# A change to a kernel

A Trainium2 kernel in raw Bass. Each change is traced through the code before it is run; then its result is given, and at the end why.

## The inputs

From the reference program:

~~~python
kernel_name = 'mk_decoder_preln_d1_seqx_r8_404d3a'
~~~

The reference program's inputs, by name, type and shape:

~~~text
x: float32 [4, 256, 256]
ctx_2048: float32 [4, 256, 256]
L0_attn_w_qkv: float32 [768, 256]
L0_attn_w_o: float32 [256, 256]
L0_ffn_w1: float32 [1024, 256]
L0_ffn_b1: float32 [1024]
L0_ffn_w2: float32 [256, 1024]
L0_ffn_b2: float32 [256]
~~~

## The kernel

This version passes the check below. Parts that the changes do not touch are left out, as marked.

~~~python
from contextlib import ExitStack
import concourse.bass as bass
from concourse import mybir
ALU = mybir.AluOpType
ACT = mybir.ActivationFunctionType
AX = mybir.AxisListType
F32 = mybir.dt.float32
F32R = mybir.dt.float32r
BF16 = mybir.dt.bfloat16
P = 128
MAXROW = 96
NEG = -1.0e30
ROUND = 12582912.0
EPS_LN = 1e-5
EPS_RMS = 1e-6
EPS_Q = 1e-5
S_RING = 2
# ... lines 18 to 20 left out
        self.u, self.kind, self.b, self.c, self.heads, self.first = u, kind, b, c, heads, first
        self.end = first + heads
def plan(B):
    units, first = [], 0
    for kind, heads in (("self", 8), ("cross", 4)):
        for b in range(B):
            for c in range(2):
                units.append(Unit(len(units), kind, b, c, heads, first))
                first += heads
    n1 = 2 * B
    dense = {u: [] for u in range(-1, len(units) + 3)}
    for b in range(1, B):
        dense[2 * b - 2].append(("qkv", b))
# ... lines 34 to 50 stand in the diff
    H2 = 8
    HD2 = S // H2
    INNER = w1.shape[0]
    C = S // P
    J = INNER // P
    SCALE1 = float(HD) ** -0.5
    SCALE2 = float(HD2) ** -0.5
    HC = H // 2
    R1, R2 = HD, HD2
    assert C == 2 and D == 2 * P and 3 * R2 == MAXROW and 3 * R1 <= MAXROW
    units, dense, stack_slot = plan(B)
    NU = len(units)
    gen_of, n = {}, 0
    def count(piece):
        nonlocal n
        for i in range(GEN_USES[piece[0]]):
            gen_of[piece + (i,)] = n
            n += 1
# ... lines 69 to 74 stand in the diff
        for piece in dense[u]:
            count(piece)
    with ExitStack() as stack:
        def sb(name, shape, dt=F32):
            return stack.enter_context(nc.sbuf_tensor(name, shape, dt))
        def sem(name):
            return stack.enter_context(nc.semaphore(name))
        ps_s = stack.enter_context(nc.psum_tensor("ps_s", [P, S_RING, 512], F32))
        ps_t = stack.enter_context(nc.psum_tensor("ps_t", [P, T_RING, 512], F32))
        ps_v = stack.enter_context(nc.psum_tensor("ps_v", [P, 512], F32))
        ps_g = stack.enter_context(nc.psum_tensor("ps_g", [P, 2, 512], F32))
# ... lines 86 to 94 stand in the diff
        wo_raw = sb("wo_raw", [P, 2, D])
        wqkv_t = sb("wqkv_t", [P, 2, 3 * D])
        wo_t = sb("wo_t", [P, 2, D])
        w_raw = sb("w_raw", [P, INNER * D // P])
        w_sign = sb("w_sign", [P, INNER * D // P], BF16)
        w1_t = sb("w1_t", [P, 2, INNER], BF16)
        w2_t = sb("w2_t", [P, J, D], BF16)
        w_abs = sb("w_abs", [P, 2])
        w_mean = sb("w_mean", [P, 2])
        b1_all = sb("b1_all", [P, INNER])
        b2_all = sb("b2_all", [P, D])
        stats = sb("stats", [P, 3, B, C, 6])
        mv = sb("mv", [P, 3, B, C, 2])
        var_e = sb("var_e", [P, 3, B, C])
        rstd = sb("rstd", [P, 3, B, C])
# ... lines 110 to 114 left out
        k_hi = sb("k_hi", [P, C, S], F32R)
        k_lo = sb("k_lo", [P, C, S], F32R)
        v_pad = sb("v_pad", [P, 2, C, H, 32])
        q_st = sb("q_st", [P, 2, HC, C, S], F32R)
        k_st = sb("k_st", [P, 2, HC, C, S], F32R)
# ... lines 120 to 126 stand in the diff
        y2_lo = sb("y2_lo", [P, C, D], F32R)
        ctx_raw = sb("ctx_raw", [P, 2, C, D])
        ctx_t = sb("ctx_t", [P, B, 2, S])
        ctx_st = sb("ctx_st", [MAXROW, H2, D])
        def cross(st, b):
            return st[:, b // 2].rearrange("p (b h) c t -> p b (h c) t", b=2)[:, b % 2]
        def cross_free(eng, b):
            eng.wait_ge(s["t_full"], units[2 * (B - 2 + b // 2) + 1].end)
        y3_q = sb("y3_q", [P, C, D], BF16)
        y3_t = sb("y3_t", [P, 2, S], BF16)
        sc = sb("sc", [P, B, 16, C])
        hid = v_pad[:].rearrange("p a c h e -> p a (c h e)")
        junk = sb("junk", [P, INNER], BF16)
        h_q = w_sign[:].rearrange("p (c i) -> p c i", c=C)
        h_m = w_raw[:, 0:INNER]
        y3 = w_raw[:, INNER:INNER + C * D].rearrange("p (c f) -> p c f", c=C)
# ... lines 143 to 157 stand in the diff
            s[name] = [sem(f"{name}{b}") for b in range(B)]
        x_in = [s[f"x_in{b}"] for b in range(B)]
        row_in = [s["row_in0"], s["row_in1"]]
        gen_full = [s["gen_full0"], s["gen_full1"]]
        gen_free = [s["gen_free0"], s["gen_free1"]]
        def gen(piece, i=0):
            k = gen_of[piece + (i,)]
            return k, ps_g[:, k % 2, :]
        def wait_gen_free(eng, k):
            if k >= 2:
                eng.wait_ge(gen_free[k % 2], k // 2)
        def wait_gen_done(eng, piece, i=0):
            k = gen_of[piece + (i,)]
            eng.wait_ge(gen_free[k % 2], k // 2 + 1)
        def wait_gen_full(eng, k):
            eng.wait_ge(gen_full[k % 2], k // 2 + 1)
# ... lines 174 to 187 left out
        l_seq = {(0, b): b + 1 for b in range(B)}
# ... lines 189 to 194 left out
        def _(sp):
            def load_ctx(b):
                if b >= 2:
                    wait_gen_done(sp, ("ctx_t", b - 2))
                sp.dma_start(ctx_raw[:, b % 2], ctx[b].rearrange("(c p) n -> p c n", p=P)).then_inc(s["ctx_in"][b], 16)
                if b >= 1:
                    sp.wait_ge(s["k2_ready"], b)
                for g in range(3):
# ... lines 203 to 208 stand in the diff
                                                       ((k_hi, k_lo, k_hi), k_st, "k_stacked"))):
                    wait_gen_done(sp, ("qkv", b), 1 + i)
                    for g, part in enumerate(parts):
                        sp.dma_start(
                            st[R1 * g:R1 * (g + 1), b % 2].bitcast(F32), part[:].bitcast(F32)
                        ).then_inc(s[done][b], 16)
            def y2_store(b):
                sp.wait_ge(s["y2_hi_ready"], b + 1)
                sp.dma_start(scratch[b, 0].rearrange("(c p) f -> p c f", p=P),
                             y2_hi[:].bitcast(F32)).then_inc(s["y2_out"][b], 16)
                sp.wait_ge(s["y2_lo_ready"], b + 1)
# ... lines 220 to 227 left out
            def max_rows(un):
                wait_gen_done(sp, ("max", un.u))
                if un.kind == "self":
                    dst = q_st[MAXROW:MAXROW + 1, un.b % 2, :, un.c, :]
                else:
                    dst = cross(q_st, un.b)[MAXROW:MAXROW + 1, 4 * un.c:4 * un.c + 4, :]
                sp.dma_start(dst.bitcast(F32), neg[0:un.heads, un.u % 2].bitcast(F32)).then_inc(row_in[un.u % 2], 16)
            sp.dma_start(xs[:, 0], x[0].rearrange("(c p) f -> p c f", p=P)).then_inc(x_in[0], 16)
            sp.dma_start(wq_raw[:], w_qkv.rearrange("(o p) f -> p o f", p=P)).then_inc(s["wqkv_in"], 16)
            for b in range(1, B):
                sp.dma_start(xs[:, b], x[b].rearrange("(c p) f -> p c f", p=P)).then_inc(x_in[b], 16)
# ... lines 239 to 245 stand in the diff
            sp.dma_start(b2_all[:], bass.AP(tensor=b2.tensor, offset=b2.offset, ap=[[0, P], [1, D]])).then_inc(s["bias_in"], 16)
            for u in range(-1, NU + 3):
                for b in stack_slot.get(u, ()):
                    y2_stack(b)
                if u + 1 < NU:
                    max_rows(units[u + 1])
# ... lines 252 to 258 stand in the diff
                    if piece == "w1_t":
                        sp.wait_ge(s["sign_done"], 1)
                        sp.dma_start(w_raw[:].rearrange("p (o f) -> p o f", o=C),
                                     w2.rearrange("(o p) f -> p o f", p=P)).then_inc(s["w2_in"], 16)
                    if piece == "ffn_down":
                        for c in range(C):
                            wait_gen_done(sp, ("ffn_down", b), C + c)
                            sp.dma_start(out[b, c * P:(c + 1) * P, :], xs[:, b, c, :]).then_inc(s["out_stored"], 16)
            sp.wait_ge(s["out_stored"], 16 * B * C)
        @block.gpsimd
        def _(pool):
            steps = [0]
            def link(ins):
                steps[0] += 1
# ... lines 273 to 311 stand in the diff
                        pool.tensor_tensor(y2_lo[:], y2[:], y2_hi[:].bitcast(F32), ALU.subtract).then_inc(s["y2_lo_ready"], 1)
# ... lines 313 to 327 stand in the diff
            def link(ins):
                steps[0] += 1
                ins.then_inc(s["act_step"], 1)
                act.wait_ge(s["act_step"], steps[0])
            def weights(w, w_in, col, t_dst):
# ... lines 333 to 335 left out
                for i in range(2):
                    k, tile = gen((w, 0), i)
                    wait_gen_full(act, k)
                    act.activation(t_dst(i), tile.bitcast(BF16).rearrange("p (j o) -> p j o", j=J),
                                   ACT.Copy).then_inc(gen_free[k % 2], 1)
            def qkv(b):
                k, tile = gen(("qkv", b), 0)
                wait_gen_full(act, k)
                act.activation(x_t[:], tile.rearrange("p (f t) -> p f t", f=2), ACT.Copy).then_inc(gen_free[k % 2], 1)
                for i, (hi, stacked, ready) in enumerate(((q_hi, "q_stacked", "q_hi_ready"), (k_hi, "k_stacked", "k_hi_ready"))):
                    k, tile = gen(("qkv", b), 1 + i)
                    wait_gen_full(act, k)
                    if b >= 1:
                        act.wait_ge(s[stacked][b - 1], 48)
                    act.activation(hi[:], tile.rearrange("p (c t) -> p c t", c=C), ACT.Copy).then_inc(s[ready], 1)
                k, tile = gen(("qkv", b), 3)
                wait_gen_full(act, k)
# ... lines 353 to 359 stand in the diff
                act.activation(dst[:, :, :, 1, HD:2 * HD], src[:, :, :, 1, :], ACT.Copy).then_inc(gen_free[k % 2], 1)
            def exps(un):
                if un.u >= 2:
                    act.wait_ge(s["pv_full"], un.u - 1)
                for i in range(un.heads):
                    t = un.first + i
                    act.wait_ge(s["t_full"], t + 1)
# ... lines 367 to 376 stand in the diff
                                   accum_out=sc[:, b, 10, c:c + 1]).then_inc(s["sq_done"], 1)
                    act.wait_ge(s["sq_done"], C * b + c + 1)
            def piece_of(piece, b):
                if piece == "qkv":
                    qkv(b)
                if piece == "wo_t":
                    k, tile = gen((piece, 0))
                    wait_gen_full(act, k)
                    act.activation(wo_t[:], tile.rearrange("p (e o) -> p e o", e=2), ACT.Copy).then_inc(gen_free[k % 2], 1)
                if piece == "w1_t":
                    weights("w1_t", "w1_in", 0, lambda i: w1_t[:, i, :].rearrange("p (j o) -> p j o", j=J))
                if piece == "w2_t":
                    weights("w2_t", "w2_in", 1, lambda i: w2_t[:, :, i * P:(i + 1) * P])
                    k, tile = gen((piece, 0), 2)
                    wait_gen_full(act, k)
                    act.activation(w_mean[:], tile[:, 0:2], ACT.Copy, scale=1.0 / (INNER * D)).then_inc(gen_free[k % 2], 1)
                if piece == "ctx_t":
# ... lines 394 to 407 stand in the diff
                        act.activation(h_t[:, c], tile.bitcast(BF16).rearrange("p (j t) -> p j t", j=J),
                                       ACT.Copy).then_inc(gen_free[k % 2], 1)
            for i in range(3):
                k, tile = gen(("wqkv_t", 0), i)
                wait_gen_full(act, k)
                src = tile.rearrange("p (f o) -> p f o", f=2)
                dst = wqkv_t[:, :, i * D:(i + 1) * D]
                if i < 2:
                    for f in range(2):
                        last = act.activation(dst[:, f].rearrange("p (c d h) -> p c h d", c=C, d=HD),
                                              src[:, f].rearrange("p (c h d) -> p c h d", c=C, d=HD), ACT.Copy)
                else:
                    last = act.activation(dst, src, ACT.Copy)
# ... lines 421 to 426 stand in the diff
                    piece_of(piece, b)
        @block.vector
        def _(dve):
            steps = [0]
            def link(ins):
# ... lines 432 to 441 stand in the diff
                dve.tensor_scalar(var_e[:, l, b, :], mv[:, l, b, :, 1], EPS_LN, None, ALU.add).then_inc(s["var_ready"], 1)
            def normalise(l, b, dst):
                dve.wait_ge(s["rstd_ready"], l_seq[(l, b)])
                for c in range(C):
                    last = dve.tensor_scalar(dst[:, c, :], xs[:, b, c, :], mv[:, l, b, c, 0:1],
                                             rstd[:, l, b, c:c + 1], ALU.subtract, ALU.mult)
                return last
            def norm1(b):
                if b >= 1:
                    wait_gen_done(dve, ("qkv", b - 1))
                normalise(0, b, y1).then_inc(s["y1_ready"], 1)
            def qkv(b):
                for i, (hi, lo, stacked, ready) in enumerate((
                        (q_hi, q_lo, "q_stacked", "q_hi_ready"),
                        (k_hi, k_lo, "k_stacked", "k_hi_ready"))):
                    k, tile = gen(("qkv", b), 1 + i)
                    wait_gen_full(dve, k)
                    dve.wait_ge(s[ready], b + 1)
                    if b >= 1:
                        dve.wait_ge(s[stacked][b - 1], 48)
                    dve.tensor_tensor(lo[:], tile.rearrange("p (c t) -> p c t", c=C), hi[:].bitcast(F32),
# ... lines 463 to 480 stand in the diff
                if un.u >= 2:
# ... lines 482 to 503 stand in the diff
                if b >= 1:
                    dve.wait_ge(s["y2_out"][b - 1], 32)
                dve.tensor_copy(y2_hi[:], y2[:]).then_inc(s["y2_hi_ready"], 1)
            def hi_context(b):
# ... lines 508 to 587 stand in the diff
                        ffn_norm(b)
                    if piece == "ffn_up":
# ... lines 590 to 597 stand in the diff
                k, tile = gen(piece, i)
                wait_gen_free(pe, k)
                if idn is identb:
                    tile = tile.bitcast(BF16)
                at = 0
                for src, rows in blocks:
                    last = pe.transpose(tile[0:rows, at:at + P], src, idn[:])
                    at += P
                last.then_inc(gen_full[k % 2], 1)
            def products(piece, i, groups):
                k, tile = gen(piece, i)
                wait_gen_free(pe, k)
                for a, e, terms in groups:
                    for j, (lhs, rhs) in enumerate(terms):
                        last = pe.matmul(tile[:, a:e], lhs, rhs, start=(j == 0), stop=(j == len(terms) - 1))
                last.then_inc(gen_full[k % 2], 1)
            def qkv(b):
                pe.wait_ge(s["y1_ready"], b + 1)
                turns(("qkv", b), 0, [(y1[:, c, f * P:(f + 1) * P], P) for f in range(2) for c in range(C)])
                wait_gen_done(pe, ("qkv", b))
# ... lines 618 to 624 left out
            def scores(un, i):
                h = un.first + i
                q, k = stack_tiles(un)[i]
                if h >= S_RING:
# ... lines 629 to 639 stand in the diff
                q, k = stack_tiles(un)[i]
                if t >= T_RING:
                    pe.wait_ge(s["exp_done"], t - T_RING + 1)
# ... lines 643 to 657 stand in the diff
                        for r in range(2):
                            for n in range(2):
                                for g in range(4):
# ... lines 661 to 665 left out
                                    last = pe.matmul(ps_v[32 * g:32 * g + 32, a:o + 256], lhs, rhs,
                                                     start=(r == 0 and n == 0), stop=(r == 1 and n == 1))
                    else:
                        for n in range(2):
                            for g in range(4):
                                at = (4 * un.c + g) * 32
                                lhs = ones[:, 0:32] if den else ctx_t[:, un.b, n, at:at + 32]
                                last = pe.matmul(ps_v[32 * g:32 * g + 32, o:o + 256], lhs,
                                                 prob(un, g)[:, n * 256:(n + 1) * 256], start=(n == 0), stop=(n == 1))
                last.then_inc(s["pv_full"], 1)
            def piece_of(piece, b):
# ... lines 677 to 686 left out
                if piece == "w2_t":
                    pe.wait_ge(s["sign_done"], 2)
                    w = w_sign[:].rearrange("p (c j q) -> p c j q", c=C, j=J)
                    for c in range(C):
                        turns((piece, 0), c, [(w[:, c, j, :], P) for j in range(J)], identb)
                    products((piece, 0), 2, [(0, 2, [(ones[:], w_abs[:])])])
                if piece == "ctx_t":
                    pe.wait_ge(s["ctx_in"][b], 16)
# ... lines 695 to 713 stand in the diff
                        pe.wait_ge(s["hq_ready"], C * b + c + 1)
                        turns((piece, b), c, [(h_q[:, c, j * P:(j + 1) * P], P) for j in range(J)], identb)
                    wait_gen_done(pe, ("w2_t", 0), 1)
# ... lines 717 to 719 left out
            pe.wait_ge(s["const_ready"], 1)
# ... lines 721 to 723 left out
            wait_gen_done(pe, ("wqkv_t", 0), 2)
            qkv(0)
            for u in range(-1, NU + 3):
                un = units[u] if 0 <= u < NU else None
                nx = units[u + 1] if u + 1 < NU else None
                if nx and nx.kind == "self" and nx.c == 0:
                    pe.wait_ge(s["q_stacked"][nx.b], 48)
                    pe.wait_ge(s["k_stacked"][nx.b], 48)
                if nx and nx.kind == "cross" and nx.c == 0:
                    pe.wait_ge(s["q2_in"][nx.b], 48)
                    pe.wait_ge(s["k2_ready"], nx.b + 1)
                if un:
                    pe.wait_ge(row_in[u % 2], 16 * (u // 2 + 1))
                for i in range(8):
                    if un and i < un.heads:
# ... lines 739 to 744 stand in the diff
                    turns(("max", nx.u), 0, [(mx[:, nx.u % 2, m * step:(m + 1) * step], step) for m in range(2)])
                for piece, b in dense[u]:
                    piece_of(piece, b)
# ... lines 748 to 750 left out
def kernel(**inputs):
# ... lines 752 to 756 left out
    for name in _INS:
        a = np.ascontiguousarray(inputs[name])
        arrays[f"in_{name}"] = a
        args.append(nc.dram_tensor(f"in_{name}", a.shape, mybir.dt.from_np(a.dtype), kind="ExternalInput").ap())
# ... lines 761 to 766 left out
~~~

## The check

Each version is built for the chip and then run in the instruction-level simulator with its race detector on. The run must end, and the outputs must be finite and agree with the reference within bounds. A version can fail by a data race, a semaphore race, a deadlock, NaN or inf, wrong values, a read of memory that it has not written, or a refusal by the build. The simulator fills memory that was never written with NaN and refuses most reads of bytes that still belong to an earlier tile.

## Change 1, to the kernel above

~~~diff
--- before.py
+++ after.py
@@ -34,17 +34,19 @@
     dense[-1].append(("wo_t", 0))
     for b in range(B):
         dense[2 * b + 3].append(("proj", b))
+        dense[2 * b + 4].append(("norm2", b))
         dense[n1 - 2 + b].append(("ctx_t", b))
-        dense[n1 + 2 * b + 2].append(("ffn_norm", b))
-        dense[n1 + 2 * b + 3].append(("ffn_up", b))
-        dense[n1 + 2 * b + 4].append(("ffn_down", b))
+    for b in range(B):
+        last = n1 + 2 * b + 1
+        dense[last + 1].append(("ffn_norm", b))
+        dense[last + 2].append(("ffn_up", b))
+        dense[last + 3].append(("ffn_down", b))
     dense[1].append(("w1_t", 0))
     dense[3].append(("w2_t", 0))
-    stack_slot = {n1 - 2 + b: [b] for b in range(B - 1)}
-    stack_slot[n1 + 2] = [B - 1]
+    stack_slot = {n1 - 2: [0], n1 - 1: [1], n1 + 1: [2], n1 + 3: [3]}
     return units, dense, stack_slot
-GEN_USES = {"wqkv_t": 3, "wo_t": 1, "ctx_t": 1, "w1_t": 2, "w2_t": 3, "qkv": 4, "proj": 1,
-            "ffn_norm": 1, "ffn_up": 4, "ffn_down": 4}
+GEN_USES = {"wqkv_t": 3, "wo_t": 1, "ctx_t": 1, "w1_t": 2, "w2_t": 3, "qkv": 4, "proj": 1, "norm2": 0,
+            "ffn_norm": 0, "ffn_up": 5, "ffn_down": 4}
 def decoder(nc, x, ctx, w_qkv, w_o, w1, b1, w2, b2, out, scratch):
     B, S, D = x.shape
     H, HD = 16, D // 16
@@ -69,6 +71,10 @@
     count(("wqkv_t", 0))
     count(("qkv", 0))
     for u in range(-1, NU + 3):
+        if 0 < u <= NU:
+            for i in range(2):
+                gen_of[("den", u - 1, i)] = n
+                n += 1
         if u + 1 < NU:
             gen_of[("max", u + 1, 0)] = n
             n += 1
@@ -86,9 +92,9 @@
         xs = sb("xs", [P, B, C, D])
         ident = sb("ident", [P, P])
         identb = sb("identb", [P, P], BF16)
-        mask_s = sb("mask_s", [P, P], BF16)
-        mask_t = sb("mask_t", [P, P], BF16)
-        half = sb("half", [P, 2])
+        identr = sb("identr", [P, P], F32R)
+        mask = sb("mask", [P, C, P], F32R)
+        expo = sb("expo", [P, 2, 2])
         ones = sb("ones", [P, P])
         pair_ones = sb("pair_ones", [P, 2, 32])
         wq_raw = sb("wq_raw", [P, 6, D])
@@ -120,7 +126,8 @@
         mx = sb("mx", [P, 2, 16])
         neg = sb("neg", [HC, 2, S], F32R)
         probs = sb("probs", [P, 2, HC * 384])
-        rec = sb("rec", [P, S])
+        summed = sb("summed", [P, 2, 512])
+        rec = sb("rec", [P, C, 8])
         ret = sb("ret", [P, S])
         attn_t = sb("attn_t", [P, 2, C, S])
         y2_hi = sb("y2_hi", [P, C, D], F32R)
@@ -143,15 +150,15 @@
         y3_m = w_raw[:, INNER + C * D:INNER + 2 * C * D].rearrange("p (c f) -> p c f", c=C)
         h_t = sb("h_t", [P, C, J, P], BF16)
         names = """x2b_ready x_in0 x_in1 x_in2 x_in3 wqkv_in wo_in w1_in w2_in bias_in
-            const_ready const_step pads_ready
+            const_ready const_step pads0_ready pads1_ready mask_done sum_ready rec_ready
             gen_full0 gen_full1 gen_free0 gen_free1
-            s_full s_free t_full exp_done pv_full pv_free
+            s_full s_free t_full exp_done pv_full attended
               sign_done
             y1_ready  q_hi_ready  k_hi_ready  v_ready
              row_in0 row_in1
             var_ready rstd_ready y2_hi_ready y2_lo_ready k2_hi_ready k2_ready
-             scale1_in scale1_out  y3q_ready   gelu_done sq_done
-            scale2_in scale2_out hq_ready   out_stored
+             peak1_ready scale1_out  y3q_ready   gelu_done sq_done
+            peak2_ready scale2_out round2_done hq_ready   out_stored
             dve_step act_step pool_step""".split()
         s = {name: sem(name) for name in names}
         for name in ("q_stacked", "k_stacked", "ctx_in", "ctx_st_in", "y2_out", "q2_in"):
@@ -203,6 +210,8 @@
                     sp.dma_start(ctx_st[R2 * g:R2 * (g + 1)],
                                  ctx[b].rearrange("(h d) n -> d h n", d=R2)).then_inc(s["ctx_st_in"][b], 16)
             def restack(b):
+                if b == 1:
+                    sp.wait_ge(s["pads1_ready"], 2)
                 if b >= 2:
                     sp.wait_ge(s["t_full"], units[2 * (b - 2) + 1].end)
                 for i, (parts, st, done) in enumerate((((q_hi, q_hi, q_lo), q_st, "q_stacked"),
@@ -239,7 +248,7 @@
             sp.dma_start(wo_raw[:], w_o.rearrange("(o p) f -> p o f", p=P)).then_inc(s["wo_in"], 16)
             sp.dma_start(w_raw[:].rearrange("p (o f) -> p o f", o=J),
                          w1.rearrange("(o p) f -> p o f", p=P)).then_inc(s["w1_in"], 16)
-            sp.wait_ge(s["pads_ready"], 2)
+            sp.wait_ge(s["pads0_ready"], 2)
             restack(0)
             load_ctx(0)
             sp.dma_start(b1_all[:], bass.AP(tensor=b1.tensor, offset=b1.offset, ap=[[0, P], [1, INNER]])).then_inc(s["bias_in"], 16)
@@ -252,7 +261,7 @@
                 for piece, b in dense[u]:
                     if piece == "qkv":
                         restack(b)
-                    if piece == "proj":
+                    if piece == "norm2":
                         y2_store(b)
                     if piece == "ctx_t" and b + 1 < B:
                         load_ctx(b + 1)
@@ -273,39 +282,68 @@
                 ins.then_inc(s["pool_step"], 1)
                 pool.wait_ge(s["pool_step"], steps[0])
             pool.memset(ident[:], 0.0).then_inc(s["const_step"], 1)
-            pool.memset(half[:], -0.5)
-            pool.memset(mask_s[:], 0.0).then_inc(s["const_step"], 1)
-            pool.memset(mask_t[:], 0.0).then_inc(s["const_step"], 1)
+            pool.memset(expo[:, 0, :], -0.5)
+            pool.memset(expo[:, 1, :], -1.0)
             pool.memset(ones[:], 1.0)
             pool.memset(pair_ones[:], 0.0).then_inc(s["const_step"], 1)
-            pool.wait_ge(s["const_step"], 4)
+            pool.memset(h_m[:, 0:P], 0.0).then_inc(s["const_step"], 1)
+            pool.wait_ge(s["const_step"], 3)
             link(pool.affine_select(out=ident[:], in_=ident[:], compare_op=ALU.not_equal, fill=1.0, base=0,
-                               pattern=[[-1, P]], channel_multiplier=1))
+                                    pattern=[[-1, P]], channel_multiplier=1))
             pool.tensor_copy(identb[:], ident[:])
-            pool.affine_select(out=mask_s[:], in_=mask_s[:], compare_op=ALU.is_ge, fill=NEG, base=0,
-                               pattern=[[-1, P]], channel_multiplier=1)
-            pool.affine_select(out=mask_t[:], in_=mask_t[:], compare_op=ALU.is_ge, fill=NEG, base=0,
-                               pattern=[[1, P]], channel_multiplier=-1)
+            pool.tensor_copy(identr[:], ident[:])
+            for c in range(C):
+                pool.affine_select(out=mask[:, c, :], in_=h_m[:, 0:P], compare_op=ALU.is_ge, fill=NEG, base=0,
+                                   pattern=[[-1, P]], channel_multiplier=1)
             pool.memset(pair_ones[:, 0, 0:16], 1.0)
             pool.memset(pair_ones[:, 1, 16:32], 1.0).then_inc(s["const_ready"], 1)
+            link(pool.memset(k_st[:, 0].bitcast(F32), 0.0))
+            link(pool.memset(k_st[MAXROW:MAXROW + 1, 0].bitcast(F32), 1.0))
+            pool.sem_inc(s["pads0_ready"], 1)
             splits = [0]
             def lo_context(b):
                 pool.wait_ge(s["k2_hi_ready"], b + 1)
                 k2 = cross(k_st, b)[R2:2 * R2]
                 pool.wait_ge(s["y2_lo_ready"], splits[0])
+                pool.wait_ge(s["mask_done"], masks[0])
                 pool.tensor_tensor(k2, ctx_st[R2:2 * R2], k2.bitcast(F32), ALU.subtract).then_inc(s["k2_ready"], 1)
                 pool.wait_ge(s["k2_ready"], b + 1)
+            masks = [0]
+            def causal(un):
+                for i in range(0, un.heads, 2):
+                    pool.wait_ge(s["exp_done"], un.first + i + 2)
+                    p = probs[:, un.u % 2, i * 384:(i + 2) * 384].rearrange("p (h w) -> p h w", h=2)[:, :, 0:2 * P]
+                    p = p.rearrange("p h (c m) -> p h c m", c=C)
+                    pool.affine_select(out=p, in_=p, compare_op=ALU.is_ge, fill=0.0, base=0,
+                                       pattern=[[0, 2], [0, C], [1, P]], channel_multiplier=-1).then_inc(s["mask_done"], 1)
+                    masks[0] += 1
             def inverse_root(l, b):
                 pool.wait_ge(s["var_ready"], l_seq[(l, b)])
-                pool.tensor_tensor(rstd[:, l, b, :], var_e[:, l, b, :], half[:], ALU.pow).then_inc(s["rstd_ready"], 1)
+                pool.tensor_tensor(rstd[:, l, b, :], var_e[:, l, b, :], expo[:, 0, :], ALU.pow).then_inc(s["rstd_ready"], 1)
+            def quant_scale(b, peak, rms, root_dim, w, g, a):
+                v = sc[:, b]
+                link(pool.tensor_tensor(v[:, 3, :], v[:, peak, :], v[:, rms, :], ALU.mult))
+                link(pool.tensor_scalar(v[:, 4, :], v[:, 3, :], 1.0 / root_dim, EPS_Q, ALU.mult, ALU.max))
+                link(pool.tensor_tensor(v[:, 5, :], v[:, 4, :], expo[:, 1, :], ALU.pow))
+                link(pool.tensor_scalar(v[:, a, :], v[:, 4, :], w_mean[:, w:w + 1], 1.0 / 127.0, ALU.mult, ALU.mult))
+                link(pool.tensor_tensor(v[:, 3, :], v[:, 5, :], v[:, rms, :], ALU.mult))
+                return pool.tensor_scalar(v[:, g, :], v[:, 3, :], 127.0 / root_dim, None, ALU.mult)
             for b in range(B):
                 inverse_root(0, b)
+                if b == 0:
+                    link(pool.memset(k_st[:, 1].bitcast(F32), 0.0))
+                    link(pool.memset(k_st[MAXROW:MAXROW + 1, 1].bitcast(F32), 1.0))
+                    pool.sem_inc(s["pads1_ready"], 1)
             for u in range(-1, NU + 3):
+                if 0 <= u < NU and units[u].kind == "self":
+                    causal(units[u])
                 for piece, b in dense[u]:
+                    v = sc[:, b]
                     if piece == "ctx_t":
                         lo_context(b)
                     if piece == "proj":
                         inverse_root(1, b)
+                    if piece == "norm2":
                         pool.wait_ge(s["y2_hi_ready"], b + 1)
                         if b >= 1:
                             pool.wait_ge(s["y2_out"][b - 1], 32)
@@ -313,15 +351,24 @@
                         splits[0] = b + 1
                     if piece == "ffn_norm":
                         inverse_root(2, b)
-                        pool.wait_ge(s["scale1_in"], b + 1)
-                        pool.tensor_tensor(sc[:, b, 1, :], sc[:, b, 0, :], half[:], ALU.pow).then_inc(s["scale1_out"], 1)
-                        pool.wait_ge(s["bias_in"], 32)
+                        pool.wait_ge(s["rstd_ready"], l_seq[(2, b)])
+                        link(pool.tensor_tensor(v[:, 3, :], mv[:, 2, b, :, 1], rstd[:, 2, b, :], ALU.mult))
+                        link(pool.tensor_tensor(v[:, 4, :], v[:, 3, :], rstd[:, 2, b, :], ALU.mult))
+                        link(pool.tensor_scalar(v[:, 0, :], v[:, 4, :], EPS_RMS, None, ALU.add))
+                        link(pool.tensor_tensor(v[:, 1, :], v[:, 0, :], expo[:, 0, :], ALU.pow))
+                        if b == 0:
+                            wait_gen_done(pool, ("w2_t", 0), 2)
+                            pool.wait_ge(s["bias_in"], 32)
+                        pool.wait_ge(s["peak1_ready"], b + 1)
+                        quant_scale(b, 2, 1, D ** 0.5, 0, 6, 9).then_inc(s["scale1_out"], 1)
                         for c in range(C):
                             pool.tensor_tensor(xs[:, b, c, :], xs[:, b, c, :], b2_all[:], ALU.add).then_inc(s["x2b_ready"], 1)
                     if piece == "ffn_up":
-                        for c in range(C):
-                            pool.wait_ge(s["scale2_in"], C * b + c + 1)
-                            pool.tensor_tensor(sc[:, b, 8, c:c + 1], sc[:, b, 7, c:c + 1], half[:, 0:1], ALU.pow).then_inc(s["scale2_out"], 1)
+                        pool.wait_ge(s["sq_done"], C * (b + 1))
+                        link(pool.tensor_scalar(v[:, 7, :], v[:, 10, :], 1.0 / INNER, EPS_RMS, ALU.mult, ALU.add))
+                        link(pool.tensor_tensor(v[:, 8, :], v[:, 7, :], expo[:, 0, :], ALU.pow))
+                        pool.wait_ge(s["peak2_ready"], C * (b + 1))
+                        quant_scale(b, 11, 8, INNER ** 0.5, 1, 12, 13).then_inc(s["scale2_out"], 1)
         @block.scalar
         def _(act):
             steps = [0]
@@ -353,7 +400,7 @@
                 if b >= 2:
                     act.wait_ge(s["pv_full"], 2 * b - 2)
                 if b == 0:
-                    act.wait_ge(s["pads_ready"], 2)
+                    act.wait_ge(s["pads1_ready"], 1)
                 dst = v_pad[:, b % 2].rearrange("p t (g r) e -> p t g r e", r=2)
                 src = tile.rearrange("p (t g r d) -> p t g r d", t=C, r=2, d=HD)
                 act.activation(dst[:, :, :, 0, 0:HD], src[:, :, :, 0, :], ACT.Copy)
@@ -367,10 +414,15 @@
                     src = ps_t[:, t % T_RING, P:512] if un.kind == "self" else ps_t[:, t % T_RING, :]
                     act.activation(prob(un, i), src, ACT.Exp,
                                    scale=SCALE1 if un.kind == "self" else SCALE2).then_inc(s["exp_done"], 1)
+            def sums(un):
+                act.wait_ge(s["pv_full"], un.u + 1)
+                if un.u >= 2:
+                    act.wait_ge(s["attended"], un.u - 1)
+                act.activation(summed[:, un.u % 2], ps_v[:], ACT.Copy).then_inc(s["sum_ready"], 1)
             def ffn_up(b):
                 for c in range(C):
                     for i in range(2):
-                        wait_gen_done(act, ("ffn_up", b), 2 * c + i)
+                        wait_gen_done(act, ("ffn_up", b), 1 + 2 * c + i)
                     act.activation(hid[:, c, :], hid[:, c, :], ACT.Gelu).then_inc(s["gelu_done"], 1)
                     act.wait_ge(s["gelu_done"], C * b + c + 1)
                     act.activation(junk[:], hid[:, c, :], ACT.Square,
@@ -394,14 +446,17 @@
                     k, tile = gen((piece, b))
                     wait_gen_full(act, k)
                     act.activation(ctx_t[:, b], tile.rearrange("p (k t) -> p k t", k=2), ACT.Copy).then_inc(gen_free[k % 2], 1)
-                if piece == "ffn_norm":
+                if piece == "ffn_up":
                     k, tile = gen((piece, b))
                     wait_gen_full(act, k)
                     act.activation(y3_t[:], tile[:, 0:256].bitcast(BF16).rearrange("p (f t) -> p f t", f=2),
                                    ACT.Copy).then_inc(gen_free[k % 2], 1)
-                if piece == "ffn_up":
                     ffn_up(b)
                 if piece == "ffn_down":
+                    act.wait_ge(s["scale2_out"], b + 1)
+                    for c in range(C):
+                        act.activation(hid[:, c, :], hid[:, c, :], ACT.Copy, scale=sc[:, b, 12, c:c + 1],
+                                       bias=ROUND).then_inc(s["round2_done"], 1)
                     for c in range(C):
                         k, tile = gen((piece, b), c)
                         wait_gen_full(act, k)
@@ -421,6 +476,8 @@
                 last.then_inc(gen_free[k % 2], 1)
             qkv(0)
             for u in range(-1, NU + 3):
+                if 0 < u <= NU:
+                    sums(units[u - 1])
                 if 0 <= u < NU:
                     exps(units[u])
                 for piece, b in dense[u]:
@@ -432,10 +489,9 @@
                 steps[0] += 1
                 ins.then_inc(s["dve_step"], 1)
                 dve.wait_ge(s["dve_step"], steps[0])
+            def row_stats(l, b, c):
+                return dve.bn_stats(stats[:, l, b, c, :], xs[:, b, c, :])
             def variance(l, b):
-                for c in range(C):
-                    last = dve.bn_stats(stats[:, l, b, c, :], xs[:, b, c, :])
-                link(last)
                 for c in range(C):
                     last = dve.bn_aggr(mv[:, l, b, c, :], stats[:, l, b, c, :])
                 link(last)
@@ -463,18 +519,17 @@
                                       ALU.subtract).then_inc(gen_free[k % 2], 1)
                 if b + 1 < B:
                     norm1(b + 1)
-            def maxima(un):
-                for i in range(un.heads):
-                    h = un.first + i
-                    dve.wait_ge(s["s_full"], h + 1)
-                    tile = ps_s[:, h % S_RING, :]
-                    if un.kind == "self":
-                        dve.tensor_reduce(mx[:, un.u % 2, i:i + 1], tile[:, 0:P], AX.X, ALU.max)
-                        last = dve.tensor_reduce(mx[:, un.u % 2, 8 + i:9 + i], tile[:, 256:512], AX.X, ALU.max)
-                    else:
-                        last = dve.tensor_reduce(mx[:, un.u % 2, 0:8].rearrange("p (m h) -> p m h", m=2)[:, :, i],
-                                                 tile.rearrange("p (m n) -> p m n", m=2), AX.X, ALU.max)
-                    last.then_inc(s["s_free"], 1)
+            def maximum(un, i):
+                h = un.first + i
+                dve.wait_ge(s["s_full"], h + 1)
+                tile = ps_s[:, h % S_RING, :]
+                if un.kind == "self":
+                    dve.tensor_reduce(mx[:, un.u % 2, i:i + 1], tile[:, 0:P], AX.X, ALU.max)
+                    last = dve.tensor_reduce(mx[:, un.u % 2, 8 + i:9 + i], tile[:, 256:512], AX.X, ALU.max)
+                else:
+                    last = dve.tensor_reduce(mx[:, un.u % 2, 0:8].rearrange("p (m h) -> p m h", m=2)[:, :, i],
+                                             tile.rearrange("p (m n) -> p m n", m=2), AX.X, ALU.max)
+                last.then_inc(s["s_free"], 1)
             def negated(un):
                 k, tile = gen(("max", un.u))
                 wait_gen_full(dve, k)
@@ -482,22 +537,35 @@
                     dve.wait_ge(row_in[un.u % 2], 16 * (un.u // 2))
                 dve.tensor_scalar(neg[0:un.heads, un.u % 2], tile[0:un.heads, 0:256], -1.0, None,
                                   ALU.mult).then_inc(gen_free[k % 2], 1)
+            def denominators(un):
+                k, tile = gen(("den", un.u), 0)
+                wait_gen_full(dve, k)
+                step = P // un.heads
+                dve.reciprocal(rec[:, :, 0:un.heads], tile[:, 0:256].rearrange("p (c h d) -> p c h d", c=C, d=step)[:, :, :, 0]
+                               ).then_inc(gen_free[k % 2], 1)
             def attended(un):
-                dve.wait_ge(s["pv_full"], un.u + 1)
-                link(dve.reciprocal(rec[:], ps_v[:, 256:512]))
-                if un.kind == "self":
-                    dve.tensor_tensor(attn_t[:, un.b % 2, un.c, :], ps_v[:, 0:256], rec[:], ALU.mult).then_inc(s["pv_free"], 1)
-                else:
-                    dve.tensor_tensor(ret[:], ps_v[:, 0:256], rec[:], ALU.mult).then_inc(s["pv_free"], 1)
-                    dve.wait_ge(s["pv_free"], un.u + 1)
+                k, tile = gen(("den", un.u), 1)
+                wait_gen_full(dve, k)
+                dst = attn_t[:, un.b % 2, un.c, :] if un.kind == "self" else ret[:]
+                dve.tensor_tensor(dst, tile[:, 0:256], summed[:, un.u % 2, 0:256], ALU.mult).then_inc(gen_free[k % 2], 1)
+                wait_gen_done(dve, ("den", un.u), 1)
+                if un.kind == "cross":
                     link(dve.tensor_tensor(xs[:, un.b, un.c, :], xs[:, un.b, un.c, :], ret[:], ALU.add))
+                    link(row_stats(2, un.b, un.c))
+                    if un.c == C - 1:
+                        variance(2, un.b)
+                dve.sem_inc(s["attended"], 1)
             def proj(b):
                 k, tile = gen(("proj", b))
                 wait_gen_full(dve, k)
                 dve.tensor_tensor(xs[:, b], tile.rearrange("p (c f) -> p c f", c=C), xs[:, b],
                                   ALU.add).then_inc(gen_free[k % 2], 1)
                 wait_gen_done(dve, ("proj", b))
+                for c in range(C):
+                    last = row_stats(1, b, c)
+                link(last)
                 variance(1, b)
+            def norm2(b):
                 if b >= 1:
                     dve.wait_ge(s["y2_lo_ready"], b)
                 link(normalise(1, b, y2))
@@ -508,80 +576,72 @@
                 dve.wait_ge(s["ctx_st_in"][b], 48)
                 cross_free(dve, b)
                 dve.tensor_copy(cross(k_st, b)[0:MAXROW], ctx_st[:]).then_inc(s["k2_hi_ready"], 1)
-            def quant_scale(b, cs, rms, peak, root_dim, w, g, a):
+            def ffn_norm(b):
+                link(normalise(2, b, y3))
+                dve.tensor_reduce(sc[:, b, 2, :], y3, AX.X, ALU.max, apply_absolute_value=True).then_inc(s["peak1_ready"], 1)
+            def ffn_up(b):
                 v = sc[:, b]
-                link(dve.tensor_tensor(v[:, 3, cs], v[:, peak, cs], v[:, rms, cs], ALU.mult))
-                link(dve.tensor_scalar(v[:, 4, cs], v[:, 3, cs], 1.0 / root_dim, EPS_Q, ALU.mult, ALU.max))
-                link(dve.reciprocal(v[:, 5, cs], v[:, 4, cs]))
-                link(dve.tensor_scalar(v[:, a, cs], v[:, 4, cs], w_mean[:, w:w + 1], 1.0 / 127.0, ALU.mult, ALU.mult))
-                link(dve.tensor_tensor(v[:, 3, cs], v[:, 5, cs], v[:, rms, cs], ALU.mult))
-                link(dve.tensor_scalar(v[:, g, cs], v[:, 3, cs], 127.0 / root_dim, None, ALU.mult))
-            def ffn_norm(b):
-                v = sc[:, b]
-                variance(2, b)
-                link(normalise(2, b, y3))
-                link(dve.tensor_tensor(v[:, 3, :], mv[:, 2, b, :, 1], rstd[:, 2, b, :], ALU.mult))
-                link(dve.tensor_tensor(v[:, 4, :], v[:, 3, :], rstd[:, 2, b, :], ALU.mult))
-                dve.tensor_scalar(v[:, 0, :], v[:, 4, :], EPS_RMS, None, ALU.add).then_inc(s["scale1_in"], 1)
-                link(dve.tensor_reduce(v[:, 2, :], y3, AX.X, ALU.max, apply_absolute_value=True))
                 dve.wait_ge(s["scale1_out"], b + 1)
-                if b == 0:
-                    wait_gen_done(dve, ("w2_t", 0), 2)
-                quant_scale(b, slice(0, C), 1, 2, D ** 0.5, 0, 6, 9)
                 for c in range(C):
                     last = dve.tensor_scalar(y3_m[:, c, :], y3[:, c, :], v[:, 6, c:c + 1], ROUND, ALU.mult, ALU.add)
                 link(last)
                 dve.tensor_scalar(y3_q[:], y3_m, -ROUND, None, ALU.add).then_inc(s["y3q_ready"], 1)
-            def ffn_up(b):
-                v = sc[:, b]
                 if b == 0:
                     dve.wait_ge(s["bias_in"], 32)
                 for c in range(C):
                     for i in range(2):
-                        k, tile = gen(("ffn_up", b), 2 * c + i)
+                        k, tile = gen(("ffn_up", b), 1 + 2 * c + i)
                         wait_gen_full(dve, k)
-                        dst = hid[:, c, i * 512:(i + 1) * 512]
-                        dve.scalar_tensor_tensor(out=dst, in0=tile, scalar=v[:, 9, c:c + 1],
+                        dve.scalar_tensor_tensor(out=hid[:, c, i * 512:(i + 1) * 512], in0=tile, scalar=v[:, 9, c:c + 1],
                                                  in1=b1_all[:, i * 512:(i + 1) * 512], op0=ALU.mult,
                                                  op1=ALU.add).then_inc(gen_free[k % 2], 1)
                 for c in range(C):
-                    dve.wait_ge(s["sq_done"], C * b + c + 1)
-                    dve.tensor_scalar(v[:, 7, c:c + 1], v[:, 10, c:c + 1], 1.0 / INNER, EPS_RMS,
-                                      ALU.mult, ALU.add).then_inc(s["scale2_in"], 1)
-                    link(dve.tensor_reduce(v[:, 11, c:c + 1], hid[:, c, :], AX.X, ALU.max, apply_absolute_value=True))
-                    dve.wait_ge(s["scale2_out"], C * b + c + 1)
-                    quant_scale(b, slice(c, c + 1), 8, 11, INNER ** 0.5, 1, 12, 13)
-                    link(dve.tensor_scalar(h_m, hid[:, c, :], v[:, 12, c:c + 1], ROUND, ALU.mult, ALU.add))
-                    dve.tensor_scalar(h_q[:, c, :], h_m, -ROUND, None, ALU.add).then_inc(s["hq_ready"], 1)
-                    dve.wait_ge(s["hq_ready"], C * b + c + 1)
+                    dve.wait_ge(s["gelu_done"], C * b + c + 1)
+                    dve.tensor_reduce(v[:, 11, c:c + 1], hid[:, c, :], AX.X, ALU.max,
+                                      apply_absolute_value=True).then_inc(s["peak2_ready"], 1)
             def ffn_down(b):
+                for c in range(C):
+                    dve.wait_ge(s["round2_done"], C * b + c + 1)
+                    dve.tensor_scalar(h_q[:, c, :], hid[:, c, :], -ROUND, None, ALU.add).then_inc(s["hq_ready"], 1)
                 for c in range(C):
                     k, tile = gen(("ffn_down", b), C + c)
                     wait_gen_full(dve, k)
                     dve.wait_ge(s["x2b_ready"], C * b + c + 1)
                     dve.scalar_tensor_tensor(out=xs[:, b, c, :], in0=tile[:, 0:D], scalar=sc[:, b, 13, c:c + 1],
                                              in1=xs[:, b, c, :], op0=ALU.mult, op1=ALU.add).then_inc(gen_free[k % 2], 1)
-            dve.wait_ge(x_in[0], 16)
-            variance(0, 0)
-            dve.memset(v_pad[:], 0.0)
-            dve.memset(q_st[:, 0].bitcast(F32), 0.0)
-            dve.memset(q_st[:, 1].bitcast(F32), 0.0)
+            def first_norm(b):
+                dve.wait_ge(x_in[b], 16)
+                for c in range(C):
+                    last = row_stats(0, b, c)
+                link(last)
+                variance(0, b)
+            dve.memset(q_st[:, 0].bitcast(F32), 0.0).then_inc(s["pads0_ready"], 1)
+            first_norm(0)
+            link(dve.memset(v_pad[:], 0.0))
             norm1(0)
-            link(dve.memset(k_st[:].bitcast(F32), 0.0))
-            dve.memset(k_st[MAXROW:MAXROW + 1].bitcast(F32), 1.0).then_inc(s["pads_ready"], 2)
+            dve.memset(q_st[:, 1].bitcast(F32), 0.0).then_inc(s["pads1_ready"], 1)
             for b in range(1, B):
-                dve.wait_ge(x_in[b], 16)
-                variance(0, b)
+                first_norm(b)
             qkv(0)
             for u in range(-1, NU + 3):
-                if u + 1 < NU:
-                    maxima(units[u + 1])
-                    negated(units[u + 1])
+                nx = units[u + 1] if u + 1 < NU else None
+                old = units[u - 1] if 0 < u <= NU else None
+                for i in range(8):
+                    if nx and i < nx.heads:
+                        maximum(nx, i)
+                    if old and i == 1:
+                        denominators(old)
+                    if old and i == 3:
+                        attended(old)
+                if nx:
+                    negated(nx)
                 for piece, b in dense[u]:
                     if piece == "qkv":
                         qkv(b)
                     if piece == "proj":
                         proj(b)
+                    if piece == "norm2":
+                        norm2(b)
                     if piece == "ctx_t":
                         hi_context(b)
                     if piece == "ffn_norm":
@@ -590,8 +650,6 @@
                         ffn_up(b)
                     if piece == "ffn_down":
                         ffn_down(b)
-                if 0 <= u < NU:
-                    attended(units[u])
         @block.tensor
         def _(pe):
             def turns(piece, i, blocks, idn=ident):
@@ -629,11 +687,11 @@
                     pe.wait_ge(s["s_free"], h - S_RING + 1)
                 tile = ps_s[:, h % S_RING, :]
                 for m in range(2):
-                    last = pe.matmul(tile[:, m * 256:(m + 1) * 256], q[0:MAXROW, m * P:(m + 1) * P], k[0:MAXROW, :],
-                                     start=True, stop=(un.kind == "cross"))
-                    if un.kind == "self":
-                        a = m * 256 + m * P
-                        last = pe.matmul(tile[:, a:a + P], identb[:], mask_s[:], start=False, stop=True)
+                    last = pe.matmul(tile[:, m * 256:(m + 1) * 256], q[:, m * P:(m + 1) * P], k[:, :],
+                                     start=(m == 0), stop=(un.kind == "cross" and m == 1), skip_group_check=True)
+                if un.kind == "self":
+                    diagonal = bass.AP(tensor=tile.tensor, offset=tile.offset, ap=[list(tile.ap[0]), [256 + P, 2], [1, P]])
+                    last = pe.matmul(diagonal, identr[:], mask[:], start=False, stop=True, skip_group_check=True)
                 last.then_inc(s["s_full"], 1)
             def scores_t(un, i):
                 t = un.first + i
@@ -643,15 +701,22 @@
                 tile = ps_t[:, t % T_RING, :]
                 for n in ((1, 0) if un.kind == "self" else (0, 1)):
                     a = (1 - n) * 256 if un.kind == "self" else n * 256
-                    last = pe.matmul(tile[:, a:a + 256], k[0:MAXROW + 1, n * P:(n + 1) * P], q[0:MAXROW + 1, :],
-                                     start=True, stop=(un.kind == "cross"))
-                    if un.kind == "self":
-                        last = pe.matmul(tile[:, a + n * P:a + (n + 1) * P], identb[:], mask_t[:], start=False, stop=True)
+                    last = pe.matmul(tile[:, a:a + 256], k[:, n * P:(n + 1) * P], q[:, :], start=True, stop=True)
                 last.then_inc(s["t_full"], 1)
+            def denominators(un):
+                pe.wait_ge(s["sum_ready"], un.u + 1)
+                turns(("den", un.u), 0, [(summed[:, un.u % 2, 256 + c * P:256 + (c + 1) * P], P) for c in range(C)])
+            def spread(un):
+                wait_gen_done(pe, ("den", un.u), 0)
+                turns(("den", un.u), 1, [(rec[:, c, 0:un.heads].unsqueeze(2).to_broadcast([P, un.heads, P // un.heads]), P)
+                                         for c in range(C)])
             def values(un):
-                pe.wait_ge(s["exp_done"], un.end)
+                if un.kind == "self":
+                    pe.wait_ge(s["mask_done"], (un.u + 1) * 4)
+                else:
+                    pe.wait_ge(s["exp_done"], un.end)
                 if un.u >= 1:
-                    pe.wait_ge(s["pv_free"], un.u)
+                    pe.wait_ge(s["sum_ready"], un.u)
                 for den in range(2):
                     o = 256 * den
                     if un.kind == "self":
@@ -695,19 +760,18 @@
                     turns((piece, b), 0, [(ctx_raw[:, b % 2, c, n * P:(n + 1) * P], P) for n in range(2) for c in range(C)])
                 if piece == "proj":
                     wait_gen_done(pe, ("wo_t", 0))
-                    pe.wait_ge(s["pv_free"], 2 * b + 2)
+                    pe.wait_ge(s["attended"], 2 * b + 2)
                     products((piece, b), 0, [
                         (c * D, (c + 1) * D, [(attn_t[:, b % 2, e, c * P:(c + 1) * P], wo_t[:, e, :]) for e in range(2)])
                         for c in range(C)])
-                if piece == "ffn_norm":
+                if piece == "ffn_up":
                     pe.wait_ge(s["y3q_ready"], b + 1)
                     turns((piece, b), 0, [(y3_q[:, c, f * P:(f + 1) * P], P) for f in range(2) for c in range(C)], identb)
-                if piece == "ffn_up":
-                    wait_gen_done(pe, ("ffn_norm", b))
+                    wait_gen_done(pe, ("ffn_up", b))
                     wait_gen_done(pe, ("w1_t", 0), 1)
                     for c in range(C):
                         for i in range(2):
-                            products((piece, b), 2 * c + i, [
+                            products((piece, b), 1 + 2 * c + i, [
                                 (0, 512, [(y3_t[:, f, c * P:(c + 1) * P], w1_t[:, f, i * 512:(i + 1) * 512]) for f in range(2)])])
                 if piece == "ffn_down":
                     for c in range(C):
@@ -739,6 +803,10 @@
                         scores_t(un, i)
                     if nx and i < nx.heads:
                         scores(nx, i)
+                    if 0 < u <= NU and i == 1:
+                        denominators(units[u - 1])
+                    if 0 < u <= NU and i == 3:
+                        spread(units[u - 1])
                 if nx:
                     pe.wait_ge(s["s_free"], nx.end)
                     step = nx.heads
~~~

### Trace

1. The diff, in order.
- `plan`: adds `norm2` at 2b+4 and rewrites the FFN placement with the same numbers. `stack_slot` becomes {n1-2:[0], n1-1:[1], n1+1:[2], n1+3:[3]}.
- `GEN_USES` and counting: `ffn_norm` uses 0, `ffn_up` 5, and two `den` uses per unit in `ps_g`.
- Buffers: `mask_s`, `mask_t` and `half` go. `identr`, `mask` (F32R), `expo` and `summed` come, and `rec` becomes [P, C, 8].
- Semaphores: `pads0_ready`, `pads1_ready`, `mask_done`, `sum_ready`, `rec_ready`, `attended`, `peak1_ready`, `peak2_ready`, `round2_done`.
- SP: waits on `pads1_ready` for b == 1 and `pads0_ready` at the start; `y2_store` moves to `norm2`.
- Pool: new constants, with `h_m[:, 0:P]` as the zero source; k_st padding, `causal` and `quant_scale`.
- ACT: v_pad wait on `pads1_ready` >= 1; `sums`; the second rounding.
- DVE: maxima interleaved with denominators and `attended`; scales moved away; memsets reordered.
- PE: full 128-row scores, one mask matmul, `denominators`, `spread`, new waits.

2. Generation order. For u=0, PE's `den` index would need u-1 >= 0, so there are none. For u=1, `gen_of` gives den(0,0), den(0,1), max(2), then the dense pieces. PE at u=1 issues `denominators(units[0])` after i=1, `spread` after i=3, then max, then dense. DVE reads them in the same order. At u=NU, `0 < u <= NU` holds and nx is None, but `for i in range(8)` still reaches i=1 and i=3. The order agrees.

3. PE scores with 128 rows: do rows 96 to 127 hold anything unwritten? DVE memsets all of `q_st[:, 0]` and `q_st[:, 1]`. Pool memsets each k_st slot to 0 and row 96 to 1.0, with `link` between the two. `restack(0)` waits for `pads0_ready` >= 2 (one from DVE, one from Pool), and `restack(1)` for `pads1_ready` >= 2. The bytes are written. On reuse, row 96 of q_st holds an old negated maximum r, so the scores become s+r and the new row is -(m+r). That is constant over keys for one query, so the softmax division removes it.

4. The accumulation in `ps_s`. `start=(m == 0)` clears the bits of the bank, then m=1 writes columns 256 to 511, whose bits are clear, and so overwrites. The Trainium skill's PSUM page states this rule under its zero region. The mask matmul steps 384: columns 0..127 and 384..511, the two diagonal blocks. Its moving operand is 2x128 = 256 columns. identr.T times mask gives mask[p, j], NEG where j > p. The values are right.

5. Who writes `mask`, and from what? Pool does `pool.memset(h_m[:, 0:P], 0.0).then_inc(s["const_step"], 1)`, then `affine_select(out=mask[:, c, :], in_=h_m[:, 0:P], ...)` for c = 0, 1. Increments on `const_step`: ident 1, pair_ones 2, h_m 3, and `wait_ge(..., 3)` covers all of them. Inside Pool the order is good.
But `h_m = w_raw[:, 0:INNER]`, an alias of the weight staging buffer. Does anything else touch w_raw at startup? SP issues `sp.dma_start(w_raw[:].rearrange("p (o f) -> p o f", o=J), w1...)`, which covers w_raw's columns from 0, including 0..127 on every partition.

6. Is that DMA ordered after Pool's use? The SP stream is: xs[0], wq_raw, xs[1..3], wo_raw, w_raw, and only then `sp.wait_ge(s["pads0_ready"], 2)`. Between the start of the stream and the w_raw DMA there is no wait. The printed lines run without a gap from the xs[0] load through this hunk; line 238 is the xs loop and 239 the wo_raw load. `const_ready` is waited on by PE, not by SP before this load.
In the other direction, does Pool wait for `w1_in`? Its first wait is `const_step`, so no.
Thus the memset and both `affine_select` reads of w_raw[:, 0:128] are concurrent with the DMA write. If the memset lands late, 128 columns of `w_raw` become zero; if the DMA lands between the memset and the `affine_select` reads, the mask holds weights. Nothing orders the pair on any schedule.

7. `pads1_ready`. ACT: `if b == 0: act.wait_ge(s["pads1_ready"], 1)`. Increments come from DVE, after `q_st[:, 1]`, and from Pool, after the k_st slot 1 memsets. Either may be first, so a wait for 1 may be met by Pool alone. Is the v_pad memset protected anyway? DVE links it before `norm1(0)`, whose `y1_ready` leads through PE to `gen_full` of ("qkv", 0), on which ACT waits earlier. The data is ordered; whether the wait itself is ambiguous, a semaphore race in form, is left open. ACT reaches it after the first QKV products, much later than Pool's constants.

8. `ps_v` handover. ACT `sums` waits for `pv_full` >= u+1, copies the bank and increments `sum_ready`; PE `values(un)` waits for `sum_ready` >= un.u. The summed slot u%2 is reused after `attended` >= u-1. `attended` increments follow `wait_gen_done(dve, ("den", un.u), 1)`, so the read is complete. This holds.

9. `causal`: eight heads give four increments per self unit, and PE waits for (u+1)*4. The last self unit, u=7, gives 32. The kept region is key p <= query m in the first 256 columns, laid out for scores_t as block n=1 in columns 0..255 (with only the upper half read, 128..255) and n=0 after it. `prob` starts at column P, so the first two 128-column blocks are the two diagonals. That agrees.

10. FFN: `quant_scale` on Pool links each step, and `hid` is scaled by ACT after `scale2_out`, which follows `peak2_ready` and `sq_done` for both c. `y3_q` is then built after `scale1_out`. `expo[:, 1, :]` is -1.0, so the power is a reciprocal. Operands are in SBUF, legal for Pool. No fault appears.

11. Weighing. The w_raw collision is certain by order, since no semaphore chain joins SP's w1 load with Pool's memset and `affine_select`, and it is met in the first microseconds. The `pads1_ready` wait is at most a weaker and later fault of another class. The forecast is a data race on w_raw through the alias `h_m`, with the semaphore race as the runner-up.

Verdict before the run: it fails with a data race (chance of passing: 6 in 100).

### Result

The version was refused by the build.

~~~text
AssertionError: matmul: the stationary operand (lhsT) lowers to [[16, 128], [1, 8], [0, 16]], which must be a [K, M] pattern with exactly one free dimension (got 3 dims including the partition dim); slice or rearrange lhsT so its free dims merge (the compiler back end: "RHS AP can only have one free dimension")
  line 653, in decoder: @block.tensor
  line 809, in _: spread(units[u - 1])
  line 711, in spread: turns(("den", un.u), 1, [(rec[:, c, 0:un.heads].unsqueeze(2).to_broadcast([P, un.heads, P // un.heads]), P)
  line 662, in turns: last = pe.transpose(tile[0:rows, at:at + P], src, idn[:])
~~~

## Trying a fix

The message says that a stationary operand lowers to [[16, 128], [1, 8], [0, 16]]: partition step 16 (the row of `rec`), eight heads, and a stride-0 repeat of 16. `spread` passes this `to_broadcast` view as the transpose's source, which is the stationary operand and may have one free dimension. [1, 8] and [0, 16] cannot merge; cross units would give [1, 4], [0, 32]. The repeat must be stored contiguously. `ret` can hold it: `attended` writes `ret` only after the spread's `gen_full`, so DVE can keep the small reciprocal and copy it out broadcast. Behind the refusal stands a fault of the trace, mended too: step 6's unordered use of `w_raw` (take `summed` as the zero source, since ACT first writes it after `pv_full`); step 7's wait for either of two unordered increments is raised to 2 as well.

~~~diff
--- before.py
+++ after.py
@@ -287,5 +287,5 @@
             pool.memset(ones[:], 1.0)
             pool.memset(pair_ones[:], 0.0).then_inc(s["const_step"], 1)
-            pool.memset(h_m[:, 0:P], 0.0).then_inc(s["const_step"], 1)
+            pool.memset(summed[:, 0, 0:P], 0.0).then_inc(s["const_step"], 1)
             pool.wait_ge(s["const_step"], 3)
             link(pool.affine_select(out=ident[:], in_=ident[:], compare_op=ALU.not_equal, fill=1.0, base=0,
@@ -294,5 +294,5 @@
             pool.tensor_copy(identr[:], ident[:])
             for c in range(C):
-                pool.affine_select(out=mask[:, c, :], in_=h_m[:, 0:P], compare_op=ALU.is_ge, fill=NEG, base=0,
+                pool.affine_select(out=mask[:, c, :], in_=summed[:, 0, 0:P], compare_op=ALU.is_ge, fill=NEG, base=0,
                                    pattern=[[-1, P]], channel_multiplier=1)
             pool.memset(pair_ones[:, 0, 0:16], 1.0)
@@ -401,5 +401,5 @@
                     act.wait_ge(s["pv_full"], 2 * b - 2)
                 if b == 0:
-                    act.wait_ge(s["pads1_ready"], 1)
+                    act.wait_ge(s["pads1_ready"], 2)
                 dst = v_pad[:, b % 2].rearrange("p t (g r) e -> p t g r e", r=2)
                 src = tile.rearrange("p (t g r d) -> p t g r d", t=C, r=2, d=HD)
@@ -542,6 +542,9 @@
                 wait_gen_full(dve, k)
                 step = P // un.heads
-                dve.reciprocal(rec[:, :, 0:un.heads], tile[:, 0:256].rearrange("p (c h d) -> p c h d", c=C, d=step)[:, :, :, 0]
-                               ).then_inc(gen_free[k % 2], 1)
+                link(dve.reciprocal(rec[:, :, 0:un.heads],
+                                    tile[:, 0:256].rearrange("p (c h d) -> p c h d", c=C, d=step)[:, :, :, 0]))
+                dve.tensor_copy(ret[:].rearrange("p (c h d) -> p c h d", c=C, d=step),
+                                rec[:, :, 0:un.heads].unsqueeze(3).to_broadcast([P, C, un.heads, step])
+                                ).then_inc(gen_free[k % 2], 1)
             def attended(un):
                 k, tile = gen(("den", un.u), 1)
@@ -709,6 +712,5 @@
             def spread(un):
                 wait_gen_done(pe, ("den", un.u), 0)
-                turns(("den", un.u), 1, [(rec[:, c, 0:un.heads].unsqueeze(2).to_broadcast([P, un.heads, P // un.heads]), P)
-                                         for c in range(C)])
+                turns(("den", un.u), 1, [(ret[:, c * P:(c + 1) * P], P) for c in range(C)])
             def values(un):
                 if un.kind == "self":
~~~

Each spread source is now 128 contiguous columns, and the generation count is unchanged. `gen_free` follows the broadcast copy, so PE sees a finished `ret`, and DVE overwrites it only after PE has read it. No SBUF is added. The `w_raw` race also closes. The remaining risk is a fault in code that the refusal kept from running: full-row scores, the strided mask product, or the moved scales. Passing is likelier than not. Chance of passing: 66 in 100.

The patched version failed with a data race.

~~~text
RaceCondition: Serialization hazard (Pool instruction with Q7 core 2 reading SBUF partitions 32-47 then Pool instruction with Q7 core 0 reading SBUF partitions 32-47): the earlier instruction is Pool instruction #68 and engine Pool is only synchronized with Pool instructions through #67 when the current instruction issues; two Q7 cores both reading, or both writing, the same 16 SBUF partitions at the same time can corrupt data and hang the Pool engine (seen on trn2 hardware). Make the Pool engine wait for the earlier instruction's completion before it issues the current one.
Earlier instruction:
I-340 :  PL TensorTensor wait:S[var_ready]>=8 out=[dt.float32@rstd_set+14:[[24, 128], [1, 2]]] in=[dt.float32@var_e_set+14:[[24, 128], [1, 2]], dt.float32@expo_set:[[4, 128], [1, 2]]] op=AluOpType.pow  update:S[rstd_ready]++1
Current instruction:
[cut]
~~~

### A second try, on top of the first

The run shows that the build's refusal is gone and that a hazard it hid now shows. The earlier instruction, Pool #68, is an `inverse_root`: `var_ready` >= 8 belongs to (1, 3), `proj` of b = 3, at u = 9. `dense[9]` is [proj 3, ctx_t 3], and the change moved Pool's y2 split from `proj` to `norm2`. So `lo_context(3)` follows at once. Its operands start at partition R2 = 32, so its core 0 reads partitions 32-47, which core 2 serves in #68. Unit 9 is cross and adds no mask; its waits (`y2_lo_ready` >= 3, `mask_done` >= 32) count older instructions. The current instruction is cut from the message, but the code has no other Pool compute between. `lo_context` must also wait for the newest `rstd_ready`; a counter there covers every slot.

~~~diff
--- before.py
+++ after.py
@@ -307,7 +307,9 @@
                 pool.wait_ge(s["y2_lo_ready"], splits[0])
                 pool.wait_ge(s["mask_done"], masks[0])
+                pool.wait_ge(s["rstd_ready"], roots[0])
                 pool.tensor_tensor(k2, ctx_st[R2:2 * R2], k2.bitcast(F32), ALU.subtract).then_inc(s["k2_ready"], 1)
                 pool.wait_ge(s["k2_ready"], b + 1)
             masks = [0]
+            roots = [0]
             def causal(un):
                 for i in range(0, un.heads, 2):
@@ -320,4 +322,5 @@
             def inverse_root(l, b):
                 pool.wait_ge(s["var_ready"], l_seq[(l, b)])
+                roots[0] = l_seq[(l, b)]
                 pool.tensor_tensor(rstd[:, l, b, :], var_e[:, l, b, :], expo[:, 0, :], ALU.pow).then_inc(s["rstd_ready"], 1)
             def quant_scale(b, peak, rms, root_dim, w, g, a):
~~~

At u = 9 the wait becomes `rstd_ready` >= 8, which #68 itself raises, so core 0 cannot start on partitions 32-47 while core 2 still reads them. At u = 6 to 8 the newest Pool instruction is already covered by `mask_done` or `y2_lo_ready`. Pool waits only on its own issued work, so no deadlock is added. What remains open is the FFN tail after u = 9 and the final values, neither yet confirmed. Chance of passing: 80 in 100.

The patched version passed the check.

The pass confirms that the four edits of the two tries (zero source, wait count, contiguous copy, `rstd_ready` wait) together satisfy the check; the patched version was not run on a chip. The `rstd_ready` wait cures the second fault, and the contiguous copy in `ret` cures the refusal. Given up: the first `den` bank stays held until the broadcast copy ends. A wait after the `pow` in `inverse_root` would also serve. No run tested the `summed` or `pads1_ready` hunks alone. The lines of `l_seq` that would number layer 1 are left out, so the second try's reading of `var_ready` >= 8 as (1, 3) rests on the message's offset: 14 in `rstd_set+14` is 8 for layer 1 plus 6 for b = 3.

## Why change 1 failed

A TensorE transpose computes `in.T @ identity`, as the Trainium skill's TensorE page gives it, so the data is the stationary operand. The refusal itself supplies the rule on its free dimensions. Before the change no transpose read `rec`: DVE took the reciprocal as an ordinary `[P, S]` operand.

The second rule is in the Trainium skill's GPSIMD page: consecutive Pool instructions are no barrier between Q7 cores. The cores are counted from the operand's start partition, so two instructions with different starts can put two cores on the same 16 partitions.

Before the change the y2 split followed `inverse_root(1, b)` in the same `proj` piece, and `lo_context` waited for that split through `y2_lo_ready`. Its completion covered the older power too. Moving the split to `norm2` left the power as the newest Pool instruction, with no wait on it.

On a chip. The build refuses this version, so no program exists and nothing reaches a chip.

The trace in hindsight. No step opened the operand of `spread`. Step 1 names it, step 2 checks only the order of the `den` generations, and step 8 follows the `ps_v`, `summed` and `attended` handover around it. Step 10 tests operand legality for Pool only. The other PE transposes whose sources are printed are plain slices that keep one free dim, so this one stood out.

No step followed Pool's own order at u = 9 either. Step 1 notes that `y2_store` moves to `norm2`, but Pool's split moves with it, and nothing asked which Pool instruction then comes last before `lo_context`.

Step 11 also ranked badly: a refusal by the build comes before any race can be run. The unordered use of `h_m[:, 0:P]` beside the w1 load (steps 5 and 6) and the `pads1_ready` wait for 1 beside an unordered increment from Pool (step 7) are supported by the printed code, but no run shows either by itself. The patched version changes both. Step 7 is wrong that Pool alone may meet the wait, and the first try's "either" repeats it: ACT first waits for use 3 of `("qkv", 0)`, whose `wait_gen_free` needs use 1 freed by DVE's `lo` subtraction, and DVE raises `pads1_ready` before that. The lines of PE that fill use 3 are left out, but `turns` and `products` both begin with that wait. Pool's increment is still ordered after neither the wait nor DVE's increment, but DVE's alone already meets the wait for 1.

To carry over. When a change feeds a broadcast or rearranged view to a TensorE transpose or as lhsT, write out its [step, count] pairs and check that the free dims merge into one; a correct column count is not enough. When a change moves a Pool instruction, check which one now comes last before an instruction with another start partition, and whether a wait covers it.
